# Closing part of the kernel: slots of the last FFN steps, their order against the split tail of the final sequence, PSUM pools of the tail's transposes, engine of a residual add

A Trainium2 kernel in Tile, reviewed for correctness before it was run.

## The reference

~~~python
import numpy as np
import jax
import jax.numpy as jnp
def _softmax(x, axis=-1):
    return jax.nn.softmax(x, axis=axis)
def _gelu(x):
    return jax.nn.gelu(x, approximate=True)
def _silu(x):
    return jax.nn.silu(x)
def _sigmoid(x):
    return jax.nn.sigmoid(x)
def _layernorm(x, axis=-1, eps=1e-05):
    m = jnp.mean(x, axis=axis, keepdims=True)
    v = jnp.var(x, axis=axis, keepdims=True)
    return (x - m) / jnp.sqrt(v + eps)
def _scatter_add(tgt, idx, src, axis=0):
    return tgt.at[idx].add(src)
def _segment_sum(src, seg, n):
    return jax.ops.segment_sum(src, seg, n)
kernel_name = 'mk_seq_preln_d1_jaxref_r8_a25073'
def setup_inputs(seed: int=0):
    np.random.seed(seed)
    _w = jnp.asarray
    def _L0_attn_setup():
        import jax, jax.numpy as jnp
        import numpy as np
        N_HEADS = 16
        N_KV_HEADS = 4
        HEAD_DIM = 128
        D_MODEL = 256
        SINK = 4
        WINDOW = 32
        B, T = (2, 256)
        def _sink_window_mask(t: int) -> jnp.ndarray:
            pos = jnp.arange(t)
            q = pos[:, None]
            k = pos[None, :]
            return (k <= q) & ((k < SINK) | (k >= q - WINDOW + 1))
        def _masked_softmax(scores: jnp.ndarray, mask: jnp.ndarray) -> jnp.ndarray:
            floor = jnp.finfo(scores.dtype).min
            ms = jnp.where(mask, scores, floor)
            row_max = jnp.max(ms, axis=-1, keepdims=True)
            row_max = jnp.where(jnp.isfinite(row_max), row_max, jnp.zeros_like(row_max))
            ex = jnp.exp(ms - row_max) * mask.astype(scores.dtype)
            denom = jnp.maximum(jnp.sum(ex, axis=-1, keepdims=True), 1e-09)
            return ex / denom
        key = jax.random.key(seed)
        k0, k1, k2, k3, k4 = jax.random.split(key, 5)
        s = 1.0 / np.sqrt(D_MODEL)
        return {'x': jax.random.normal(k0, (B, T, D_MODEL), dtype=jnp.float32), 'wq': jax.random.normal(k1, (N_HEADS * HEAD_DIM, D_MODEL), dtype=jnp.float32) * s, 'wk': jax.random.normal(k2, (N_KV_HEADS * HEAD_DIM, D_MODEL), dtype=jnp.float32) * s, 'wv': jax.random.normal(k3, (N_KV_HEADS * HEAD_DIM, D_MODEL), dtype=jnp.float32) * s, 'wo': jax.random.normal(k4, (D_MODEL, N_HEADS * HEAD_DIM), dtype=jnp.float32) * s}
    _L0_attn_in = _L0_attn_setup()
    def _L0_ffn_setup():
        import jax, jax.numpy as jnp
        import numpy as np
        QMAX = 127.0
        QMIN = -128.0
        key = jax.random.key(seed)
        k1, k2, k3 = jax.random.split(key, 3)
        B, N, D, O = (4, 512, 256, 256)
        x = jax.random.normal(k1, (B, N, D), dtype=jnp.float32)
        weight = jax.random.normal(k2, (O, D), dtype=jnp.float32)
        bias = jax.random.normal(k3, (O,), dtype=jnp.float32)
        return {'x': x, 'weight': weight, 'bias': bias}
    _L0_ffn_in = _L0_ffn_setup()
    _d = {'L0_attn_x': _L0_attn_in['x'], 'L0_attn_wq': _L0_attn_in['wq'], 'L0_attn_wk': _L0_attn_in['wk'], 'L0_attn_wv': _L0_attn_in['wv'], 'L0_attn_wo': _L0_attn_in['wo'], 'L0_ffn_weight': _L0_ffn_in['weight'], 'L0_ffn_bias': _L0_ffn_in['bias']}
    _x0 = _d['L0_attn_x']
    _d['L0_attn_x'] = jax.random.normal(jax.random.fold_in(jax.random.key(seed), 1), (16, 256, 256), dtype=_x0.dtype)
    del _x0
    return _d
def reference(L0_attn_x, L0_attn_wq, L0_attn_wk, L0_attn_wv, L0_attn_wo, L0_ffn_weight, L0_ffn_bias):
    def _L0_attn_ref(x, wq, wk, wv, wo):
        import jax, jax.numpy as jnp
        import numpy as np
        N_HEADS = 16
        N_KV_HEADS = 4
        HEAD_DIM = 128
        D_MODEL = 256
        SINK = 4
        WINDOW = 32
        B, T = (2, 256)
        def _sink_window_mask(t: int) -> jnp.ndarray:
            pos = jnp.arange(t)
            q = pos[:, None]
            k = pos[None, :]
            return (k <= q) & ((k < SINK) | (k >= q - WINDOW + 1))
        def _masked_softmax(scores: jnp.ndarray, mask: jnp.ndarray) -> jnp.ndarray:
            floor = jnp.finfo(scores.dtype).min
            ms = jnp.where(mask, scores, floor)
            row_max = jnp.max(ms, axis=-1, keepdims=True)
            row_max = jnp.where(jnp.isfinite(row_max), row_max, jnp.zeros_like(row_max))
            ex = jnp.exp(ms - row_max) * mask.astype(scores.dtype)
            denom = jnp.maximum(jnp.sum(ex, axis=-1, keepdims=True), 1e-09)
            return ex / denom
        b, t, _ = x.shape
        group = N_HEADS // N_KV_HEADS
        q = (x @ wq.T).reshape(b, t, N_HEADS, HEAD_DIM).transpose(0, 2, 1, 3)
        k = (x @ wk.T).reshape(b, t, N_KV_HEADS, HEAD_DIM).transpose(0, 2, 1, 3)
        v = (x @ wv.T).reshape(b, t, N_KV_HEADS, HEAD_DIM).transpose(0, 2, 1, 3)
        k_full = jnp.repeat(k, group, axis=1)
        v_full = jnp.repeat(v, group, axis=1)
        scores = jnp.einsum('bhtd,bhsd->bhts', q, k_full) / np.sqrt(HEAD_DIM)
        mask = _sink_window_mask(t)[None, None, :, :]
        attn = _masked_softmax(scores.astype(jnp.float32), mask).astype(x.dtype)
        out = jnp.einsum('bhts,bhsd->bhtd', attn, v_full)
        out = out.transpose(0, 2, 1, 3).reshape(b, t, N_HEADS * HEAD_DIM)
        return out @ wo.T
    def _L0_ffn_ref(x, weight, bias):
        import jax, jax.numpy as jnp
        import numpy as np
        QMAX = 127.0
        QMIN = -128.0
        w_max = jnp.clip(jnp.max(jnp.abs(weight), axis=1, keepdims=True), 1e-08, None)
        w_scale = w_max / QMAX
        w_q = jnp.clip(jnp.round(weight / w_scale), QMIN, QMAX).astype(jnp.int8)
        w_scale = w_scale.squeeze(1).astype(jnp.float32)
        x_max = jnp.max(jnp.abs(x), axis=2, keepdims=True)
        x_scale = jnp.maximum(x_max / QMAX, 1e-12)
        x_q = jnp.clip(jnp.round(x / x_scale), QMIN, QMAX).astype(jnp.int8)
        acc = jnp.einsum('bnd,od->bno', x_q.astype(jnp.int32), w_q.astype(jnp.int32))
        y = acc.astype(jnp.float32) * x_scale.astype(jnp.float32) * w_scale[None, None, :]
        y = y + bias
        return y.astype(x.dtype)
    x = L0_attn_x
    x = x + _L0_attn_ref(_layernorm(x, axis=-1), L0_attn_wq, L0_attn_wk, L0_attn_wv, L0_attn_wo)
    x = x + _L0_ffn_ref(_layernorm(x, axis=-1), L0_ffn_weight, L0_ffn_bias)
    return x
_drawn_inputs = setup_inputs
def setup_inputs(seed=0):
    import zlib
    import numpy as np
    out = dict(_drawn_inputs(seed))
    spreads = {}
    factors = {}
    for name, (base, spread) in spreads.items():
        noise = np.random.default_rng([zlib.crc32(name.encode()), seed]).standard_normal(out[name].shape)
        drawn = base * np.exp(spread * noise) if base else spread * noise
        out[name] = jnp.asarray(drawn.astype(out[name].dtype))
    for name, factor in factors.items():
        out[name] = (out[name] * factor).astype(out[name].dtype)
    return out
~~~

## The kernel before

This version passed the check below.

~~~python
import math
from contextlib import ExitStack
import concourse.bass as bass
import concourse.tile as tile
from concourse import mybir
from concourse._compat import with_exitstack
from concourse.masks import make_identity
FP = mybir.dt.float32
BF = mybir.dt.bfloat16
AF = mybir.ActivationFunctionType
ALU = mybir.AluOpType
AX = mybir.AxisListType
NEG = -3.0e38
MAGIC = 12582912.0
LN_EPS = 1e-5
def in_written_order(tc):
    last = {}
    for ins in tc.nc.cur_bb.bb.instructions:
        if ins.engine in last:
            tc.add_manual_dep(
                ins, last[ins.engine].name,
                mybir.DependencyInfo(mybir.DependencyClass.NoSync, mybir.DependencyReason.DATA),
                reason="written order",
            )
        last[ins.engine] = ins
@with_exitstack
def kernel_body(
    ctx: ExitStack,
    tc: tile.TileContext,
    x: bass.AP,
    wqT: bass.AP,
    wkT: bass.AP,
    wvT: bass.AP,
    woT: bass.AP,
    wf: bass.AP,
    bias: bass.AP,
    out: bass.AP,
):
    nc = tc.nc
    pe, dve, act, pool, sp = nc.tensor, nc.vector, nc.scalar, nc.gpsimd, nc.sync
    B, T, DM = x.shape
    P = 128
    D = 128
    H = wqT.shape[1] // D
    G = wkT.shape[1] // D
    HG = H // G
    NC = DM // P
    NT = T // P
    SINK, WIN = 4, 32
    assert T == 2 * P and DM == 2 * P and HG == 4
    QB = 32
    NBLK = P // QB
    SB = T // QB
    NK = SINK + 2 * QB
    assert WIN == QB and HG * QB == P
    SCALE = 1.0 / math.sqrt(D)
    const = ctx.enter_context(tc.tile_pool(name="const", bufs=1))
    xp = ctx.enter_context(tc.tile_pool(name="xp", bufs=4))
    p1 = ctx.enter_context(tc.tile_pool(name="p1", bufs=1))
    p2 = ctx.enter_context(tc.tile_pool(name="p2", bufs=2))
    p3 = ctx.enter_context(tc.tile_pool(name="p3", bufs=3))
    ps_s = ctx.enter_context(tc.tile_pool(name="ps_s", bufs=1, space=bass.MemoryType.PSUM))
    ps_t = ctx.enter_context(tc.tile_pool(name="ps_t", bufs=1, space=bass.MemoryType.PSUM))
    ps_y = ctx.enter_context(tc.tile_pool(name="ps_y", bufs=1, space=bass.MemoryType.PSUM))
    ps_q = ctx.enter_context(tc.tile_pool(name="ps_q", bufs=1, space=bass.MemoryType.PSUM))
    ps_m = ctx.enter_context(tc.tile_pool(name="ps_m", bufs=2, space=bass.MemoryType.PSUM))
    x_v = x.rearrange("n (t p) d -> n p t d", p=P)
    out_v = out.rearrange("n (t p) d -> n p t d", p=P)
    xts = {}
    def load_x(n):
        if n < B:
            xts[n] = xp.tile([P, NT, DM], FP, tag="x", name=f"x_{n}")
            sp.dma_start(xts[n], x_v[n])
    load_x(0)
    wv_sb = const.tile([P, NC, G * D], FP, name="wv_sb")
    sp.dma_start(wv_sb, wvT.rearrange("(c p) n -> p c n", p=P))
    wk_sb = const.tile([P, NC, G * D], FP, name="wk_sb")
    sp.dma_start(wk_sb, wkT.rearrange("(c p) n -> p c n", p=P))
    wq_sb = const.tile([P, NC, H * D], FP, name="wq_sb")
    wqT_v = wqT.rearrange("(c p) n -> p c n", p=P)
    for g in range(G):
        sl = slice(g * HG * D, (g + 1) * HG * D)
        sp.dma_start(wq_sb[:, :, sl], wqT_v[:, :, sl])
    load_x(1)
    wo_sb = const.tile([P, H, DM], FP, name="wo_sb")
    wf_sb = p1.tile([P, NC, DM], FP, name="wf_sb")
    bias_bc = const.tile([P, DM], FP, name="bias_bc")
    def other_loads():
        woT_v = woT.rearrange("(h p) n -> p h n", p=P)
        for g in range(G):
            sp.dma_start(wo_sb[:, g * HG : (g + 1) * HG, :], woT_v[:, g * HG : (g + 1) * HG, :])
        sp.dma_start(wf_sb, wf.rearrange("(c p) d -> p c d", p=P))
        sp.dma_start(bias_bc, bias.partition_broadcast(P))
    ident = const.tile([P, P], FP, name="ident")
    make_identity(nc, ident)
    ident16 = const.tile([P, P], BF, name="ident16")
    ones = const.tile([P, P], FP, name="ones")
    masks = const.tile([P, NT, NBLK, NK], FP, name="masks")
    half = const.tile([P, NT], FP, name="half")
    pool.memset(half, -0.5)
    floor = const.tile([P, NBLK], FP, name="floor")
    pool.memset(floor, 1e-9)
    magic = const.tile([P, 1], FP, name="magic")
    pool.memset(magic, MAGIC)
    def keep(ap, base, cm, step):
        pool.affine_select(
            out=ap, in_=ap, compare_op=ALU.is_ge, fill=NEG, base=base,
            pattern=[[step, ap.shape[1]]], channel_multiplier=cm,
        )
    def mask_steps():
        def build(b):
            pool.memset(masks[:, 0, b, :], 0.0)
            if b < 2:
                pool.memset(masks[:, 0, b, 0:SINK], NEG)
            if b == 0:
                pool.memset(masks[:, 0, b, SINK : SINK + QB], NEG)
            for h in range(HG):
                m = masks[h * QB : (h + 1) * QB, 0, b, :]
                keep(m[:, SINK:], QB, 1, -1)
                if b == 1:
                    keep(m[:, 2 * SINK :], SINK - 1, -1, 1)
                elif b == 2:
                    keep(m[:, SINK:], -1, -1, 1)
        def others():
            like = masks[:, 0, 2:3, :]
            pool.tensor_copy(masks[:, 0, 3:, :], like)
            pool.tensor_copy(masks[:, 1], like.to_broadcast([P, NBLK, NK]))
            pool.tensor_copy(ident16, ident)
            pool.memset(ones, 1.0)
        return [lambda b=b: build(b) for b in (2, 0, 1)] + [others]
    def statistics(src, tiles, tag):
        st = p2.tile([P, NT, nc.vector.BN_STATS_DIM], FP, tag="st", name=f"st_{tag}")
        mv = p3.tile([P, NT, nc.vector.BN_AGGR_DIM], FP, tag="mv", name=f"mv_{tag}")
        for j in tiles:
            dve.bn_stats(st[:, j, :], src[:, j, :])
        for j in tiles:
            dve.bn_aggr(mv[:, j, :], st[:, j, :])
        js = slice(tiles[0], tiles[-1] + 1)
        pool.tensor_scalar(mv[:, js, 1], mv[:, js, 1], LN_EPS, None, ALU.add)
        pool.tensor_tensor(mv[:, js, 1], mv[:, js, 1], half[:, js], ALU.pow)
        return mv
    def standardise(dst, src, mv, tiles):
        for j in tiles:
            dve.tensor_scalar(dst[:, j, :], src[:, j, :], mv[:, j, 0:1], mv[:, j, 1:2], ALU.subtract, ALU.mult)
    wqfT = const.tile([P, NC, DM], BF, name="wqfT")
    wsc_bc = const.tile([P, DM], FP, name="wsc_bc")
    def ffn_weight_steps():
        ws = p1.tile([P, NC], FP, name="ws")
        wq16 = p1.tile([P, NC, DM], BF, name="wq16")
        diag = p1.tile([P, NC, P], FP, name="diag")
        wr = p1.tile([P, NC], FP, name="wr")
        def scales():
            dve.tensor_reduce(ws, wf_sb, AX.X, ALU.max, apply_absolute_value=True)
            dve.tensor_scalar(ws, ws, 1e-8, 1.0 / 127.0, ALU.max, ALU.mult)
            dve.reciprocal(wr, ws)
        def quantise():
            for c in range(NC):
                dve.tensor_scalar(wf_sb[:, c, :], wf_sb[:, c, :], wr[:, c : c + 1], MAGIC, ALU.mult, ALU.add)
            pool.tensor_scalar(wf_sb, wf_sb, MAGIC + 127.0, MAGIC - 128.0, ALU.min, ALU.max)
        def diagonals():
            for c in range(NC):
                dve.tensor_scalar_mul(diag[:, c, :], ident, ws[:, c : c + 1])
        def narrow():
            dve.tensor_scalar_add(wq16, wf_sb, -MAGIC)
        def turn():
            for c in range(NC):
                pt = ps_m.tile([P, NC, P], BF, tag="m", name=f"wt_{c}")
                for o in range(NC):
                    pe.transpose(pt[:, o, :], wq16[:, o, c * P : (c + 1) * P], ident16)
                act.copy(wqfT[:, c, :], pt.rearrange("p o n -> p (o n)"))
        def spread_scales():
            pw = ps_m.tile([P, DM], FP, tag="m", name="pw")
            for c in range(NC):
                pe.matmul(pw[:, c * P : (c + 1) * P], ones, diag[:, c, :], start=True, stop=True)
            act.copy(wsc_bc, pw)
        return [scales, quantise, diagonals, narrow, turn, spread_scales]
    REGION = {2: (0, 0), 6: (0, 1), 1: (0, 2), 7: (0, 3), 4: (1, 0), 5: (1, 1), 3: (1, 2)}
    def y_banks(name):
        return [ps_y.tile([P, NBLK, P], FP, tag=f"y{k}", name=f"{name}_{k}") for k in range(2)]
    def region(p, i):
        return p[REGION[i][0]][:, REGION[i][1]]
    def fast_queries(n, h=0):
        return n > 0 and (n, h) != (B - 1, H - 2)
    def fast_output(n):
        return 0 < n < B - 1
    def left_sums(s, a11, a12, a21, a22):
        pool.tensor_add(s[0], a21, a22)
        pool.tensor_sub(s[1], s[0], a11)
        pool.tensor_sub(s[2], a11, a21)
        pool.tensor_sub(s[3], a12, s[1])
    def right_sums(t, b11, b12, b21, b22):
        pool.tensor_sub(t[0], b12, b11)
        pool.tensor_sub(t[1], b22, t[0])
        pool.tensor_sub(t[2], b22, b12)
        pool.tensor_sub(t[3], b21, t[1])
    def products(p, factors, order=(1, 2, 6, 7, 4, 5, 3)):
        a, sa, b, sb = factors
        pairs = {
            1: (a[0][0], b[0][0]), 2: (a[0][1], b[1][0]), 6: (sa[1], sb[1]), 7: (sa[2], sb[2]),
            4: (a[1][1], sb[3]), 5: (sa[0], sb[0]), 3: (sa[3], b[1][1]),
        }
        for i in order:
            yield region(p, i), *pairs[i]
    SMALL_FIRST = (4, 5, 3, 1, 2, 6, 7)
    turn_of = [0]
    def q_bank(other, name):
        return ps_q.tile([P, NBLK, P], FP, tag=f"q{turn_of[0] ^ other}", name=name)
    def banks_of_chunk(name):
        p = [ps_m.tile([P, NBLK, P], FP, tag="m", name=f"{name}_0"), q_bank(0, f"{name}_1")]
        turn_of[0] ^= 1
        return p
    def combine(eng, p, p1, c11_u, v, c12, c21_c22):
        u = c11_u[:, 1]
        def like(x, to):
            return x if to.ndim == x.ndim else x.rearrange("p ... (k i) -> p ... k i", i=to.shape[-1])
        def two(x, to):
            return like(x.unsqueeze(1).to_broadcast([P, 2, D]), to)
        eng.tensor_add(c11_u, like(p[0][:, 0:2], c11_u), two(p1, c11_u))
        eng.tensor_add(v, like(region(p, 7), v), u)
        eng.tensor_add(c21_c22, like(p[1][:, 0:2], c21_c22), v.unsqueeze(1).to_broadcast(c21_c22.shape))
        eng.tensor_add(c12, like(region(p, 5), c12), u)
        eng.tensor_add(c12, like(region(p, 3), c12), c12)
    class Products:
        def __init__(self, p, tag, to):
            self.p, self.tag, self.to, self.p1 = p, tag, to, None
        def first(self):
            self.p1 = p3.tile([P, D], FP, tag="p1", name=f"p1_{self.tag}")
            act.copy(self.p1, region(self.p, 1))
        def both_banks(self):
            copies = [p2.tile([P, 4 - j, P], FP, tag=f"b{j}", name=f"b{j}_{self.tag}") for j in range(2)]
            for k in (1, 0):
                act.copy(copies[k], self.p[k][:, 0 : 4 - k])
            self.p = copies
            self.p1 = region(self.p, 1)
        def combine(self, eng):
            combine(eng, self.p, self.p1, *self.to)
    xns, xnT, qt, kt, vw, xn_sums, mvs = {}, {}, {}, {}, {}, {}, {}
    wq_sums = const.tile([P, G, 4, 2, D], FP, name="wq_sums")
    keys_late = {}
    wk_sums = const.tile([P, 4, 2, D], FP, name="wk_sums")
    wv_sums = const.tile([P, 4, 2, D], FP, name="wv_sums")
    def weight_sums(w, sums):
        w = w.rearrange("p c (j e d) -> p c j e d", j=2, e=2)
        left_sums([sums[:, i] for i in range(4)], *(w[:, c, :, e] for e in range(2) for c in range(NC)))
    def factors(n, w, sums, pair):
        a = [[w[:, c, (2 * pair + e) * D : (2 * pair + e + 1) * D] for c in range(NC)] for e in range(2)]
        return (
            a, [sums[:, i, pair % 2] for i in range(4)],
            xn_blocks(n), [xn_sums[n][:, i] for i in range(4)],
        )
    def xn_blocks(n):
        return [[xnT[n][:, c, j * P : (j + 1) * P] for j in range(NT)] for c in range(NC)]
    def norm_steps(n):
        def stats():
            mvs[n] = statistics(xts[n], range(NT), f"a{n}")
        def norm():
            xns[n] = p1.tile([P, NT, DM], FP, tag="xn", name=f"xn_{n}")
            standardise(xns[n], xts[n], mvs.pop(n), range(NT))
        return [stats, norm]
    def turned(n):
        xnT[n] = p2.tile([P, NC, T], FP, tag="xnT", name=f"xnT_{n}")
        pt = ps_m.tile([P, NC, T], FP, tag="m", name=f"xt_{n}")
        for c in range(NC):
            for j in range(NT):
                pe.transpose(pt[:, c, j * P : (j + 1) * P], xns[n][:, j, c * P : (c + 1) * P], ident)
        dve.tensor_copy(xnT[n], pt)
        if fast_queries(n):
            xn_sums[n] = p2.tile([P, 4, P], FP, tag="xs4", name=f"xs4_{n}")
            b = xn_blocks(n)
            right_sums([xn_sums[n][:, i] for i in range(4)], *b[0], *b[1])
    def first_sequence():
        n = 0
        mv = [statistics(xts[n], [j], f"a{n}_{j}") for j in range(NT)]
        xns[n] = p1.tile([P, NT, DM], FP, tag="xn", name=f"xn_{n}")
        xnT[n] = p2.tile([P, NC, T], FP, tag="xnT", name=f"xnT_{n}")
        for j in range(NT):
            standardise(xns[n], xts[n], mv[j], [j])
        for j in range(NT):
            pt = ps_m.tile([P, NC, P], FP, tag="m", name=f"xt_{n}_{j}")
            for c in range(NC):
                pe.transpose(pt[:, c], xns[n][:, j, c * P : (c + 1) * P], ident)
            (act.copy, dve.tensor_copy)[j](xnT[n][:, :, j * P : (j + 1) * P], pt)
    def keys_to(n, g, kb):
        k = p2.tile([P, 2, SB, NK], FP, tag="kt", name=f"kt_{n}_{g}")
        for e in range(2):
            kt[n, g + e] = k[:, e]
        dve.tensor_copy(k[:, :, :, SINK + QB :], kb)
        dve.tensor_copy(k[:, :, 1:, SINK : SINK + QB], kb[:, :, 0 : SB - 1, :])
        act.copy(k[:, :, 0, SINK : SINK + QB], kb[:, :, 0, :])
        act.copy(k[:, :, :, 0:SINK], kb[:, :, 0, 0:SINK].unsqueeze(2).to_broadcast([P, 2, SB, SINK]))
    def values_to(w, v, tiles):
        if 0 in tiles:
            sp.dma_start(w[0:SINK], v[0:SINK, 0].unsqueeze(1).to_broadcast([SINK, SB, 2 * D]))
            sp.dma_start(w[SINK : SINK + QB, 0, :], v[0:QB, 0])
            sp.dma_start(w[SINK : SINK + QB, NBLK, :], v[P - QB : P, 0])
        for t in tiles:
            sp.dma_start(w[SINK + QB : NK, t * NBLK, :], v[0:QB, t])
            for k in range(1, NBLK):
                sp.dma_start(w[SINK:NK, t * NBLK + k, :], v[(k - 1) * QB : (k + 1) * QB, t])
    def plain_keys(n, g):
        pk = ps_m.tile([P, 2, T], FP, tag="m", name=f"pk_{n}_{g}")
        for e in range(2):
            for c in range(NC):
                pe.matmul(
                    pk[:, e, :], wk_sb[:, c, (g + e) * D : (g + e + 1) * D], xnT[n][:, c, :],
                    start=(c == 0), stop=(c == NC - 1),
                )
        return lambda: keys_to(n, g, pk.rearrange("p e (k i) -> p e k i", i=QB))
    def plain_values(n, t):
        pv = ps_m.tile([P, G * D], FP, tag="m", name=f"pv_{n}_{t}")
        for c in range(NC):
            pe.matmul(
                pv, xnT[n][:, c, t * P : (t + 1) * P], wv_sb[:, c, :],
                start=(c == 0), stop=(c == NC - 1),
            )
        def rest():
            v = p2.tile([P, 3, 2, D], FP, tag="vt", name=f"vt_{n}_{t}")
            act.copy(v[:, 0:2].rearrange("p j e d -> p (j e d)"), pv)
            for p in range(2):
                if t == 0:
                    vw[n, p] = p3.tile([NK, SB, 2 * D], FP, tag="vw", name=f"vw_{n}_{p}")
                plain_values_to(vw[n, p], v[:, p].rearrange("p e d -> p (e d)"), t)
        return rest
    def plain_values_to(w, v, t):
        if t == 0:
            sp.dma_start(w[0:SINK], v[0:SINK].unsqueeze(1).to_broadcast([SINK, SB, 2 * D]))
            sp.dma_start(w[SINK : SINK + QB, 0, :], v[0:QB])
            sp.dma_start(w[SINK : SINK + QB, NBLK, :], v[P - QB : P])
        sp.dma_start(w[SINK + QB : NK, t * NBLK, :], v[0:QB])
        for k in range(1, NBLK):
            sp.dma_start(w[SINK:NK, t * NBLK + k, :], v[(k - 1) * QB : (k + 1) * QB])
    def keys(n, pair):
        p = banks_of_chunk(f"pk_{n}_{pair}")
        for to, left, right in products(p, factors(n, wk_sb, wk_sums, pair), SMALL_FIRST):
            pe.matmul(to, left, right, start=True, stop=True)
        k = p1.tile([P, 2, 3, D], FP, tag="ktmp", name=f"ktmp_{n}_{pair}")
        kb = k[:, :, 0:2].rearrange("p e j (k i) -> p e (j k) i", i=QB)
        rest = lambda: keys_to(n, 2 * pair, kb)
        keys_late[rest] = 1 + pair
        return Products(p, f"k_{n}_{pair}", (k[:, 0, 0:3:2], k[:, 1, 2], k[:, 0, 1], k[:, 1, 0:2])), rest
    def values(n, pair):
        p = banks_of_chunk(f"pv_{n}_{pair}")
        for to, left, right in products(p, factors(n, wv_sb, wv_sums, pair), SMALL_FIRST):
            pe.matmul(to, right, left, start=True, stop=True)
        v = p2.tile([P, 3, 2, D], FP, tag="vt", name=f"vt_{n}_{pair}")
        w = vw[n, pair] = p3.tile([NK, SB, 2 * D], FP, tag="vw", name=f"vw_{n}_{pair}")
        return Products(p, f"v_{n}_{pair}", (v[:, 0:3:2, 0], v[:, 2, 1], v[:, 1, 0], v[:, 0:2, 1])), (
            lambda: values_to(w, v.rearrange("p j e d -> p j (e d)"), range(NT))
        )
    def queries(n, h):
        g, hh = divmod(h, HG)
        if hh == 0:
            qt[n, g] = p2.tile([P, NT + 1, NBLK, HG, QB], FP, tag="qt", name=f"qt_{n}_{g}")
        q = qt[n, g]
        if fast_queries(n, h):
            p = [q_bank(k, f"pq_{n}_{h}_{k}") for k in range(2)]
            for to, left, right in products(p, factors(n, wq_sb, wq_sums[:, g], h // 2)):
                pe.matmul(to, left, right, start=True, stop=True)
            return Products(
                p, f"q_{n}_{h}", (q[:, 0:3:2, :, hh], q[:, 2, :, hh + 1], q[:, 1, :, hh], q[:, 0:2, :, hh + 1])
            )
        if hh == 0:
            pq = q_bank(0, f"pq_{n}_{h}")
            pq = pq.rearrange("p (e j) i -> p e (j i)", e=2)
        else:
            pq = ps_m.tile([P, 2, T], FP, tag="m", name=f"pq_{n}_{h}")
        for e in range(2):
            for c in range(NC):
                pe.matmul(
                    pq[:, e], wq_sb[:, c, (h + e) * D : (h + e + 1) * D], xnT[n][:, c, :],
                    start=(c == 0), stop=(c == NC - 1),
                )
        to = q[:, 0:NT, :, hh : hh + 2, :].rearrange("p t k h i -> p h (t k) i")
        return lambda: act.copy(to, pq.rearrange("p h (k i) -> p h k i", i=QB))
    ss, ads, oTs, pys, o_sums = {}, {}, {}, {}, {}
    wo_sums = const.tile([P, 4, H // 2, D], FP, name="wo_sums")
    def scores_and_turned(u, w):
        if u:
            n, g, t = u
            pss = ps_s.tile([P, NBLK, NK], FP, tag="s", name=f"pss_{n}_{g}_{t}")
        if w:
            sw = ss.pop(w)
            ptd = ps_t.tile([NK, NBLK * P], FP, tag="t", name=f"ptd_{w[0]}_{w[1]}_{w[2]}")
        for k in range(NBLK):
            if u:
                pe.matmul(
                    pss[:, k, :], qt[n, g][:, t, k].rearrange("p h i -> p (h i)"),
                    kt[n, g][:, t * NBLK + k, :], start=True, stop=True,
                )
            if w:
                pe.transpose(ptd[:, k * P : (k + 1) * P], sw[:, k, :], ident)
        if w:
            ad = ads[w] = p2.tile([NK, NBLK * P], FP, tag="ad", name=f"ad_{w[0]}_{w[1]}_{w[2]}")
            act.copy(ad, ptd)
        if u:
            s = ss[u] = p3.tile([P, NBLK, NK], FP, tag="sc", name=f"s_{n}_{g}_{t}")
            dve.scalar_tensor_tensor(s, pss, SCALE, masks[:, t], ALU.mult, ALU.add)
            nmax = p3.tile([P, NBLK], FP, tag="nmax", name=f"nmax_{n}_{g}_{t}")
            dve.tensor_reduce(nmax, s, AX.X, ALU.max, negate=True)
        return nmax if u else None
    def exponentials(n, g, t, nmax):
        s = ss[n, g, t]
        sm = p3.tile([P, NBLK], FP, tag="sm", name=f"sm_{n}_{g}_{t}")
        for k in range(NBLK):
            act.activation(
                s[:, k, :], s[:, k, :], AF.Exp, bias=nmax[:, k : k + 1], scale=1.0,
                accum_out=sm[:, k : k + 1],
            )
        return sm
    def normalised(n, g, t, sm):
        dve.tensor_tensor(sm, sm, floor, ALU.max)
        dve.reciprocal(sm, sm)
        s = ss[n, g, t]
        dve.tensor_mul(s, s, sm.unsqueeze(2).to_broadcast([P, NBLK, NK]))
    def times_values(n, g, t):
        ad = ads.pop((n, g, t))
        po = ps_m.tile([P, NBLK, HG, QB], FP, tag="m", name=f"po_{n}_{g}_{t}")
        for k in range(NBLK):
            pe.matmul(
                po[:, k].rearrange("p h i -> p (h i)"), vw[n, g // 2][:, t * NBLK + k, g % 2 * D : (g % 2 + 1) * D],
                ad[:, k * P : (k + 1) * P], start=True, stop=True,
            )
        def rest():
            if t == 0:
                oTs[n, g] = p2.tile([P, NT, HG, P], FP, tag="oT", name=f"oT_{n}_{g}")
            o = oTs[n, g]
            act.copy(o[:, t].rearrange("p h (k i) -> p k h i", i=QB), po)
            if t == 1 and fast_output(n):
                s = o_sums[n, g] = p2.tile([P, 4, 2, P], FP, tag="os", name=f"os_{n}_{g}")
                left_sums([s[:, i] for i in range(4)], *(o[:, j, p : p + 2] for j in range(NT) for p in (0, 2)))
        return rest
    def wo_half(g, p, half):
        h = g * HG + 2 * p
        return wo_sb[:, h : h + 2, half * D : (half + 1) * D]
    def output_weight_sums(g):
        t = [wo_sums[:, i, 2 * g : 2 * g + 2] for i in range(4)]
        right_sums(t, *(wo_half(g, p, half) for p in range(2) for half in range(2)))
    def projected(n, g, t, heads=range(HG)):
        if (g, t, heads[0]) == (0, 0, 0):
            pys[n] = y_banks(f"py_{n}")
        py, o = pys[n][t][:, 0:2].rearrange("p i d -> p (i d)"), oTs[n, g]
        last = n == B - 1
        if last and g == heads[0] == 0:
            pe.matmul(py, ident, xts[n][:, t, :], start=True, stop=False)
        for hh in heads:
            h = g * HG + hh
            pe.matmul(py, o[:, t, hh, :], wo_sb[:, h, :], start=(h == 0 and not last), stop=(h == H - 1))
        if g == G - 1 and not last:
            return lambda: dve.tensor_add(xts[n][:, t, :], xts[n][:, t, :], py)
    def projected_fast(n, g, part):
        if (g, part) == (0, 0):
            pys[n] = y_banks(f"py_{n}")
        py, o, s = pys[n], oTs[n, g], o_sums[n, g]
        t = [wo_sums[:, i, 2 * g : 2 * g + 2] for i in range(4)]
        for i, left, right in (
            ((1, o[:, 0, 0:2], wo_half(g, 0, 0)), (2, o[:, 0, 2:4], wo_half(g, 1, 0)), (4, o[:, 1, 2:4], t[3])),
            ((6, s[:, 1], t[1]), (7, s[:, 2], t[2]), (5, s[:, 0], t[0]), (3, s[:, 3], wo_half(g, 1, 1))),
        )[part]:
            for e in range(2):
                pe.matmul(
                    region(py, i), left[:, e], right[:, e],
                    start=(g == 0 and e == 0 and i in (1, 4)), stop=(g == G - 1 and e == 1 and i in (7, 3)),
                )
        if (g, part) == (G - 1, 1):
            f = p1.tile([P, 6, D], FP, tag="pc", name=f"pc_{n}")
            sums = Products(py, f"y_{n}", (f[:, 0:5:4], f[:, 5], f[:, 1], f[:, 2:4]))
            def rest():
                sums.first()
                sums.combine(dve)
                xt = xts[n].rearrange("p t (i d) -> p (t i) d", d=D)
                (pool if n < B - 2 else dve).tensor_add(xt, xt, f[:, 0:4])
            return rest
    def ffn_steps(n):
        xt = xts[n]
        tiles, tag = range(NT), f"{n}"
        h = p1.tile([P, NT, DM], FP, tag="h", name=f"h_{tag}")
        h16 = p1.tile([P, NT, DM], BF, tag="h16", name=f"h16_{tag}")
        xs = p2.tile([P, NT], FP, tag="xs", name=f"xs_{tag}")
        hT = p1.tile([P, NC, T], BF, tag="hT", name=f"hT_{tag}")
        y = p1.tile([P, NT, DM], FP, tag="yo", name=f"y_{tag}")
        got = []
        def stats():
            got.append(statistics(xt, tiles, f"f{tag}"))
        def norm():
            standardise(h, xt, got[0], tiles)
            dve.tensor_reduce(xs, h, AX.X, ALU.max, apply_absolute_value=True)
            dve.tensor_scalar(xs, xs, 1.0 / 127.0, 1e-12, ALU.mult, ALU.max)
            pool.tensor_add(xt, xt, bias_bc.unsqueeze(1).to_broadcast([P, NT, DM]))
        def quantise():
            xr = p2.tile([P, NT], FP, tag="xr", name=f"xr_{tag}")
            dve.reciprocal(xr, xs)
            for j in tiles:
                dve.scalar_tensor_tensor(
                    h[:, j, :], h[:, j, :], xr[:, j : j + 1], magic.to_broadcast([P, DM]), ALU.mult, ALU.add
                )
            pool.tensor_scalar(h, h, MAGIC + 127.0, MAGIC - 128.0, ALU.min, ALU.max)
            pool.tensor_scalar(h16, h, MAGIC, None, ALU.subtract)
        def turn():
            pt = ps_m.tile([P, NC, T], BF, tag="m", name=f"ht_{tag}")
            for c in range(NC):
                for j in tiles:
                    pe.transpose(pt[:, c, j * P : (j + 1) * P], h16[:, j, c * P : (c + 1) * P], ident16)
            act.copy(hT, pt)
        def linear():
            pa = ps_m.tile([P, NT, DM], FP, tag="m", name=f"pa_{tag}")
            for j in tiles:
                for c in range(NC):
                    pe.matmul(
                        pa[:, j, :], hT[:, c, j * P : (j + 1) * P], wqfT[:, c, :],
                        start=(c == 0), stop=(c == NC - 1),
                    )
            for j in tiles:
                dve.scalar_tensor_tensor(y[:, j, :], pa[:, j, :], xs[:, j : j + 1], wsc_bc, ALU.mult, ALU.mult)
            pool.tensor_add(y, y, xt)
            sp.dma_start(out_v[n], y)
        return [stats, norm, quantise, turn, linear]
    def last_steps(j):
        n, tag = B - 1, f"last_{j}"
        py = pys[n][j][:, 0:2].rearrange("p i d -> p (i d)")
        d, x2 = (p1.tile([P, NT, DM], FP, tag=k, name=f"{k}_{tag}")[:, 0] for k in ("h", "yo"))
        y = p1.tile([P, NT, DM], FP, tag="xn", name=f"y_{tag}")[:, 0]
        mv = p2.tile([P, nc.vector.BN_AGGR_DIM], FP, tag="mv2", name=f"mv_{tag}")
        top, by, xs = (p2.tile([P, 1], FP, tag=k, name=f"{k}_{tag}") for k in ("top", "by", "xs1"))
        hT = p1.tile([P, NC, T], BF, tag="hT", name=f"hT_{tag}")[:, :, 0:P]
        def stats():
            st = p2.tile([P, nc.vector.BN_STATS_DIM], FP, tag="st2", name=f"st_{tag}")
            dve.bn_stats(st, py)
            dve.bn_aggr(mv, st)
            pool.tensor_scalar(mv[:, 1:2], mv[:, 1:2], LN_EPS, None, ALU.add)
            pool.tensor_tensor(mv[:, 1:2], mv[:, 1:2], half[:, 0:1], ALU.pow)
            dve.tensor_scalar(d, py, mv[:, 0:1], None, ALU.subtract)
            dve.tensor_reduce(top, d, AX.X, ALU.max, apply_absolute_value=True)
            act.copy(x2, py)
            pool.tensor_add(x2, x2, bias_bc)
        def quantise():
            dve.tensor_scalar(top, top, mv[:, 1:2], 127e-12, ALU.mult, ALU.max)
            dve.reciprocal(by, top)
            dve.tensor_scalar(by, by, mv[:, 1:2], 127.0, ALU.mult, ALU.mult)
            pool.tensor_scalar(xs, top, 1.0 / 127.0, None, ALU.mult)
            for c in range(NC):
                k = d[:, c * P : (c + 1) * P]
                dve.tensor_scalar(k, k, by, MAGIC, ALU.mult, ALU.add)
                dve.tensor_scalar(k, k, MAGIC + 127.0, MAGIC - 128.0, ALU.min, ALU.max)
        def turn():
            for c in range(NC):
                pt = (ps_m, ps_t)[c].tile([P, P], FP, tag=("m", "t")[c], name=f"ht_{tag}_{c}")
                pe.transpose(pt, d[:, c * P : (c + 1) * P], ident)
                dve.tensor_scalar(hT[:, c], pt, MAGIC, None, ALU.subtract)
        def linear():
            pa = ps_m.tile([P, DM], FP, tag="m", name=f"pa_{tag}")
            for c in range(NC):
                pe.matmul(pa, hT[:, c], wqfT[:, c, :], start=(c == 0), stop=(c == NC - 1))
            dve.scalar_tensor_tensor(y, pa, xs, wsc_bc, ALU.mult, ALU.mult)
            dve.tensor_add(y, y, x2)
            sp.dma_start(out_v[n, :, j], y)
        return [stats, quantise, turn, linear]
    units = [(n, g, t) for n in range(B) for g in range(G) for t in range(NT)]
    units[-3], units[-2] = units[-2], units[-3]
    PER = G * NT
    LAST = ((3, 3), (4, 5), (5, 5), (6, 6), (6, 7), (7, 7), (8, 8), (9, 9))
    chunks, early, asked, shares, small = {}, {}, {}, {}, {}
    def at(slot, f, what=small):
        what.setdefault(slot, []).append(f)
    for n in range(B):
        q = (-3, -2, -1, 0, 1, 2, 3, 4)
        if n == 0:
            q = (-1, -1, 0, 0, 1, 1, 2, 4)
            for slot, f in (
                (-1, lambda: plain_values(0, 0)), (-1, lambda: plain_keys(0, 0)),
                (0, lambda: plain_values(0, 1)), (2, lambda: plain_keys(0, 2)),
            ):
                at(slot, f, early)
        else:
            for slot, f, pair in ((-5, values, 0), (-3, keys, 0), (-1, keys, 1), (1, values, 1)):
                at(n * PER + slot, lambda f=f, n=n, pair=pair: f(n, pair), chunks)
        for slot, h in zip(q, range(0, H, 2)):
            at(n * PER + slot, (n, h), asked)
    for n in range(1, B):
        first = n * PER - 9
        for slot, f in zip((first, first + 1), (0, 1)):
            at(max(slot, f), lambda n=n, f=f: norm_steps(n)[f]())
        at(max(first + 2, 2), lambda n=n: turned(n))
        at(max(first - 5, 0), lambda n=n: n > 1 and load_x(n))
    for i, (n, g, t) in enumerate(units):
        if n == 0:
            at(i + 3, lambda u=(n, g, t): projected(*u), shares)
        elif n == B - 1:
            for slot, heads in zip(LAST[i % PER], ((0, 1), (2, 3))):
                at(slot + i - i % PER, lambda u=(n, g, t, heads): projected(*u), shares)
        elif t == 1:
            for part in range(2):
                at(i + 2 + part, lambda u=(n, g, part): projected_fast(*u), shares)
    at(0, lambda: weight_sums(wv_sb, wv_sums))
    at(1, lambda: weight_sums(wk_sb, wk_sums))
    for g in range(G):
        at((2, 3, 4, 6)[g], lambda g=g: weight_sums(wq_sb[:, :, g * HG * D : (g + 1) * HG * D], wq_sums[:, g]))
        at(7 + g, lambda g=g: output_weight_sums(g))
    at(0, other_loads)
    for slot, f in zip((3, 4, 7, 8, 10, 11), ffn_weight_steps()):
        at(slot, f)
    steps = {}
    for n in range(B - 1):
        done = (n + 1) * PER + 2
        for k, slot in enumerate((1, 2, 3, 4, 5) if n < B - 2 else (0, 1, 2, 3, 4)):
            def step(n=n, k=k):
                if k == 0:
                    steps[n] = ffn_steps(n)
                steps[n][k]()
            at(done + slot, step)
    warm = ps_m.tile([P, P], FP, tag="m", name="warm")
    for _ in range(20):
        pe.transpose(warm, ident, ident)
    junk = const.tile([P, NT], FP, name="junk")
    act.copy(junk, half)
    masking = mask_steps()
    masking[0]()
    first_sequence()
    for f in masking[1:]:
        f()
    for f in early.pop(-1):
        f()()
    for u in asked.pop(-1):
        queries(*u)()
    for f in early[0]:
        f()()
    def get(i):
        return units[i] if 0 <= i < len(units) else None
    waiting, later = None, {}
    for i in range(len(units) + 2):
        u, w = get(i), get(i - 1)
        chunk = chunks.pop(i, [None])[0]
        nmax = scores_and_turned(u, w)
        if waiting:
            waiting.first()
        shared = shares.pop(i, [])
        combined = []
        for k, f in enumerate(shared):
            combined.append(f())
            if i > len(units) and k == 0:
                tail[3]()
        if u:
            sm = exponentials(*u, nmax)
        if waiting:
            waiting.combine(dve)
        waiting = None
        rests = [f() for f in early.pop(i, []) if i]
        if not shared:
            rests += [queries(n, h) for n, h in asked.pop(i, []) if not fast_queries(n, h)]
        values_out = times_values(*w) if w else None
        if chunk:
            chunk, chunk_rest = chunk()
            chunk.both_banks()
        for f in rests:
            f()
        if u:
            normalised(*u, sm)
        if w:
            values_out()
        for f in later.pop(i, []):
            f()
        for n, h in asked.pop(i, []):
            f = queries(n, h)
            if fast_queries(n, h):
                waiting = f
            else:
                f()
        if chunk:
            chunk.combine(pool)
            if chunk_rest in keys_late:
                at(i + keys_late[chunk_rest], chunk_rest, later)
            else:
                chunk_rest()
        for f in combined:
            if f:
                f()
        for f in small.pop(i, []):
            f()
        if i == len(units) - 1:
            tail = last_steps(0)
            for f in tail[:2]:
                f()
        if i == len(units):
            tail[2]()
    for f in last_steps(1):
        f()
    in_written_order(tc)
def kernel(
    L0_attn_x, L0_attn_wq, L0_attn_wk, L0_attn_wv, L0_attn_wo, L0_ffn_weight, L0_ffn_bias
):
    import numpy as np
    import concourse.bacc as bacc
    from concourse.bass_utils import run_bass_kernel_spmd
    ins = {
        "x": L0_attn_x,
        "wqT": np.asarray(L0_attn_wq).T,
        "wkT": np.asarray(L0_attn_wk).T,
        "wvT": np.asarray(L0_attn_wv).T,
        "woT": np.asarray(L0_attn_wo).T,
        "wf": L0_ffn_weight,
        "bias": L0_ffn_bias,
    }
    nc = bacc.Bacc("TRN2", target_bir_lowering=False, num_devices=1)
    arrays, args = {}, []
    for name, a in ins.items():
        a = np.ascontiguousarray(a)
        arrays[f"in_{name}_dram"] = a
        args.append(
            nc.dram_tensor(f"in_{name}_dram", a.shape, mybir.dt.from_np(a.dtype), kind="ExternalInput").ap()
        )
    args.append(nc.dram_tensor("out_dram", L0_attn_x.shape, FP, kind="ExternalOutput").ap())
    with tile.TileContext(nc) as tc:
        kernel_body(tc, *args)
    r = run_bass_kernel_spmd(nc, [arrays], core_ids=[0])
    return r.results[0]["out_dram"]
~~~

## The change

The change tidies the end of the kernel. Sequence `B - 2` now uses the same FFN slot offsets as the sequences before it and Pool for its residual add, so it loses its special case. In the last slots the critical tail of sequence `B - 1` is issued before the remaining small steps. The first of the tail's two transposes moves from `ps_m` to the score PSUM bank, and the second stays in the transpose bank; both banks are idle by then, leaving the shared `ps_m` slots free.

~~~diff
--- before.py
+++ after.py
@@ -467,9 +467,9 @@
             def rest():
                 sums.first()
                 sums.combine(dve)
                 xt = xts[n].rearrange("p t (i d) -> p (t i) d", d=D)
-                (pool if n < B - 2 else dve).tensor_add(xt, xt, f[:, 0:4])
+                pool.tensor_add(xt, xt, f[:, 0:4])
             return rest
     def ffn_steps(n):
         xt = xts[n]
         tiles, tag = range(NT), f"{n}"
@@ -542,9 +542,9 @@
                 dve.tensor_scalar(k, k, by, MAGIC, ALU.mult, ALU.add)
                 dve.tensor_scalar(k, k, MAGIC + 127.0, MAGIC - 128.0, ALU.min, ALU.max)
         def turn():
             for c in range(NC):
-                pt = (ps_m, ps_t)[c].tile([P, P], FP, tag=("m", "t")[c], name=f"ht_{tag}_{c}")
+                pt = (ps_s, ps_t)[c].tile([P, P], FP, tag="st"[c], name=f"ht_{tag}_{c}")
                 pe.transpose(pt, d[:, c * P : (c + 1) * P], ident)
                 dve.tensor_scalar(hT[:, c], pt, MAGIC, None, ALU.subtract)
         def linear():
             pa = ps_m.tile([P, DM], FP, tag="m", name=f"pa_{tag}")
@@ -600,9 +600,9 @@
         at(slot, f)
     steps = {}
     for n in range(B - 1):
         done = (n + 1) * PER + 2
-        for k, slot in enumerate((1, 2, 3, 4, 5) if n < B - 2 else (0, 1, 2, 3, 4)):
+        for k, slot in enumerate((1, 2, 3, 4, 5)):
             def step(n=n, k=k):
                 if k == 0:
                     steps[n] = ffn_steps(n)
                 steps[n][k]()
@@ -672,14 +672,14 @@
                 chunk_rest()
         for f in combined:
             if f:
                 f()
-        for f in small.pop(i, []):
-            f()
         if i == len(units) - 1:
             tail = last_steps(0)
             for f in tail[:2]:
                 f()
+        for f in small.pop(i, []):
+            f()
         if i == len(units):
             tail[2]()
     for f in last_steps(1):
         f()
~~~

## The check

The check is the build for the chip, then a run in the instruction-level simulator with its race detector on. The run must end, and the outputs must be finite and agree with the reference within bounds. The ways it can end:

A. it passes
B. a data race: two accesses to the same memory (SBUF, PSUM or DRAM) that nothing orders, a PSUM bank conflict among them
C. a semaphore race: a wait that different increments can meet, or an increment or clear that is not ordered with a wait and can change what the wait sees
D. deadlock or hang: instructions wait on each other for ever, whether the build finds the cycle, the simulator stops, or the run times out
E. NaN or inf turns up in an output or on the way
F. wrong values: finite, but they differ from the reference by more than the check allows
G. a read of memory that was never written or still holds another tile's data, or an access out of bounds
H. the build refuses the kernel: no space, an operand or instruction that the hardware rules do not allow, or a check of the builder such as low-precision accumulation
I. the chip stops the program with an error

## The review, before the run

`in_written_order(tc)` chains every instruction to the previous one on its engine. The written order therefore binds each queue, and any slot wait must be satisfiable within that order.

**Slot counts at the end.** B = 16 and PER = 8, so there are 128 units and i runs 0..129. For n = 14, `done` = 15·8 + 2 = 122. With `enumerate((1, 2, 3, 4, 5))` its steps land as follows: stats 123, norm 124, quantise 125, turn 126, linear 127. Before the change, linear was at 126.
- At i = 127 the code now runs `tail = last_steps(0)` and `tail[:2]` before `small.pop(127)`.
- So the tail's stats and quantise precede `linear` of sequence 14. Previously that linear came a whole slot earlier than the tail.

**Shared SBUF tags in `p1` (bufs=1).** The tail borrows "h", "yo", "xn" and "hT".
- "h": the last reader of `h_14` is `pool.tensor_scalar(h16, h, MAGIC, ...)` at 125. `d` is written at 127. Safe.
- "hT": it is read by linear 14 on PE at 127, and the tail first writes it in `turn` at 128. Safe.
- "xn": `xn_15` was consumed long before. Safe.
- "yo": `y_14` is declared when `ffn_steps(14)` is called at 123. Its first write is `dve.scalar_tensor_tensor(y[:, j, :], pa[:, j, :], ...)` in linear, at 127. The tail's `x2` is also "yo", and its first write is `act.copy(x2, py)` in tail stats, now written earlier in the same trip.

A slot is given at first write, and tiles of one tag are first written in written order. `x2_last_0` therefore takes the only "yo" slot ahead of `y_14`. The slot is freed only after the last access to x2, `dve.tensor_add(y, y, x2)` in `tail[3]`, issued at i = 129 under `if i > len(units) and k == 0`. That instruction is on DVE, behind the DVE write of `y_14` from i = 127. The cycle is:
- the `y_14` write waits for the release of `x2_last_0`;
- the release waits for the DVE add at 129;
- the add waits, through the manual written-order edge, for the `y_14` write.

With bufs=1 there is no second slot to break the cycle. The earlier `tile()` call for `y_14` does not help, because the slot is not reserved there. In the version before, `y_14` was written at 126 and drained by its output DMA, so x2 only had to wait.

**PSUM change.** `tag="st"[c]` gives "s" in `ps_s` and "t" in `ps_t`. A [128,128] fp32 tile is 512 B per partition and fits one bank. The last `pss` is read by DVE at 127. The last `ptd` is copied by ACT at 128 before `tail[2]`. The second tail runs after both. Pool order, capacity and dtype are fine.

**Engine change.** `pool.tensor_add(xt, xt, f[:, 0:4])` for n = 14 runs at 122 with SBUF operands only. The FFN stats read xt at 123, ordered by Tile. The arithmetic is the same.

**Output rows.** py for t = 0 of sequence 15 completes at 127: units 5 and 7 of the last group are swapped into place and `LAST[5]` is (7, 7). The shares run before the tail in that trip, so the reads are of finished sums. The `py_15` banks start at 123, after `py_14` was combined at 122.

**Numerics and uninitialised reads.** No formula changed. Every tile the tail reads is written first.

The least trusted place is the order of `tail[:2]` against `small.pop(127)`, through the "yo" tag.

Chances: A 5%, B 1%, C 1%, D 89%, E 0.5%, F 1%, G 1%, H 1%, I 0.5%.

Forecast: D

## The result

The version deadlocked.

~~~text
DeadlockException: Deadlock detected!
Tile y_14_9975 (needed by I-10187, InstTensorScalarPtr from kernel.py::513) is waiting for a slot of tag 'yo' of pool 'p1' (bufs=1); all of that tag's slots are held by yo_last_0_10158.
If the tiles on a line above must be live at the same time, raise bufs= for their tag or give some of them another tag.
  line 711, in kernel: with tile.TileContext(nc) as tc:
~~~

## The repair

A later version passed the same check. Against the failing version:

~~~diff
--- before.py
+++ after.py
@@ -517,7 +517,8 @@
     def last_steps(j):
         n, tag = B - 1, f"last_{j}"
         py = pys[n][j][:, 0:2].rearrange("p i d -> p (i d)")
-        d, x2 = (p1.tile([P, NT, DM], FP, tag=k, name=f"{k}_{tag}")[:, 0] for k in ("h", "yo"))
+        d = p1.tile([P, 2, 3, D], FP, tag="ktmp", name=f"d_{tag}")[:, 0, 0:2].rearrange("p i d -> p (i d)")
+        x2 = p1.tile([P, 6, D], FP, tag="pc", name=f"x2_{tag}")[:, 0:2].rearrange("p i d -> p (i d)")
         y = p1.tile([P, NT, DM], FP, tag="xn", name=f"y_{tag}")[:, 0]
         mv = p2.tile([P, nc.vector.BN_AGGR_DIM], FP, tag="mv2", name=f"mv_{tag}")
         top, by, xs = (p2.tile([P, 1], FP, tag=k, name=f"{k}_{tag}") for k in ("top", "by", "xs1"))
~~~

## Why

**The two halves of the change that meet.** B = 16 and PER = 8, so there are 128 units. For sequence 14, `done = (n + 1) * PER + 2` is 122. With `enumerate((1, 2, 3, 4, 5))` its last step, `linear`, falls at i = 127. The old offsets for that sequence put it at 126. The other hunk moves `for f in small.pop(i, [])` below the block `if i == len(units) - 1`, which also runs at i = 127.

**Code order.** First comes the holder. At i = 127 `tail[:2]` runs `stats` of `last_steps(0)`, and `act.copy(x2, py)` is the first write of `yo_last_0`. That takes the single slot of tag "yo" in `p1` (`bufs=1`).

Then comes the waiter. In the same trip, `linear` of sequence 14 issues `dve.scalar_tensor_tensor(y[:, j, :], pa[:, j, :], ...)`, the first write of `y_14`. The message names this instruction as `InstTensorScalarPtr from kernel.py::513`. The repair's hunk starts at line 517 with `def last_steps(j):`, and counting back from there puts 513 on that statement.

Last comes the final reader of the holder. At i = 129 `tail[3]` runs `dve.tensor_add(y, y, x2)`.

**The cycle.** The write of `y_14` waits for `yo_last_0` to be released. The release waits for the add in `tail[3]`. That add is on DVE and later in the code, and `in_written_order(tc)` makes each instruction depend on the previous one of its engine. So the add waits for the write of `y_14`. The early `tile()` call in `ffn_steps(14)` reserves nothing, since a slot is given at first write.

Each half alone looks harmless by the same count (not run). With `linear` at 126, or with the small steps ahead of the tail at 127, `y_14` is written first and `x2` merely waits for its output DMA.

**The repair.** The line that cures it is `x2 = p1.tile([P, 6, D], FP, tag="pc", ...)`. `x2` and `y_14` no longer share a slot, so both can be live at once, which the new order requires. Tag "pc" is idle by then. Its last other user is `pc_14`, read for the last time by `pool.tensor_add(xt, xt, f[:, 0:4])` at i = 122, and sequence 15 does not use `projected_fast`. This removes the cause. The slots and the order of the failing version stay.

The line that moves `d` from "h" to "ktmp" plays no part in the reported cycle. `h_14` was last read in `quantise` at i = 125, before `d` is written at 127. "ktmp" is free too: the last `keys_to` from it runs at i = 121. Moving `x2` alone should be enough (not run), as should putting the small steps back ahead of the tail (not run).

The move of the tail's first transpose to `ps_s` and of the residual add to Pool also stay in the version that passed. They have nothing to do with the failure.

**Not settled.** The message names the waiting tile and the holder. The DVE edge that closes the cycle is read from the code. Nothing shows whether the scheduler could have placed the add first without that edge, or whether there is room for a second "yo" slot, as the message suggests.

## On a chip

No program reaches the chip, because the exception is raised while the kernel is being built. A program with the same three waits would hang on hardware, since the Trainium skill's page "Debugging Trainium Hangs" lists an unsatisfiable set of dependencies or semaphore waits as a cause of kernel hangs. That second point is inferred from the page and was not run.

## The review in hindsight

The review was right. It did not stop at slot numbers: it listed every `p1` tag the tail borrows and compared first writes. The deciding step was "`x2_last_0` therefore takes the only "yo" slot ahead of `y_14`", joined to the edge from `in_written_order(tc)` that keeps the releasing add behind the blocked write. It also closed "h" and "hT" by the same count, which is why it could point at one tag. The message confirms that tag, waiter and holder; the tool calls the holder `yo_last_0`.

There is one slip. It says "units 5 and 7 of the last group are swapped into place". `units[-3], units[-2] = units[-2], units[-3]` swaps indices 125 and 126, which are positions 5 and 6 of the group. The conclusion drawn from it holds: the unit (15, 3, 0) stands at 125, and `LAST[5]` of (7, 7) puts its projection at i = 127.

## What to carry to other kernels

When a change reorders steps or shifts their slots, list every tag with few buffers that the moved steps share, and write down the order of first writes before and after. If the tag's only slot goes to a new first owner whose last access comes later in the code than the other tile's first write, and both are on one engine that is held to written order, the build deadlocks. Judge the two halves of such a change together, because both together can flip the order of first writes where neither does so alone. Where both tiles must now be live at once, give one of them a tag whose last use is already past.
